# A change to a kernel

A Trainium2 kernel in raw Bass. Each change is traced through the code before it is run; then its result is given, and at the end why.

## The inputs

The reference program's inputs, by name, type and shape:

~~~text
x: float32 [16, 64, 256]
ctx_1024: float32 [16, 1601, 256]
L0_xattn_Wq: float32 [256, 1024]
L0_xattn_Wkv: float32 [256, 2048]
L0_xattn_Wo: float32 [1024, 256]
L0_xattn_ln_g: float32 [256]
L0_xattn_ln_b: float32 [256]
L0_attn_q_heads: float32 [256, 256]
L0_attn_k_heads: float32 [256, 256]
L0_attn_v_heads: float32 [256, 256]
L0_attn_output_proj: float32 [256, 256]
L0_ffn_Wgate: float32 [256, 8]
L0_ffn_bgate: float32 [8]
L0_ffn_W1: float32 [8, 256, 512]
L0_ffn_b1: float32 [8, 512]
L0_ffn_W2: float32 [8, 256, 512]
L0_ffn_b2: float32 [8, 512]
L0_ffn_Wg: float32 [8, 512, 512]
L0_ffn_bg: float32 [8, 512]
L0_ffn_Wl: float32 [8, 512, 512]
L0_ffn_bl: float32 [8, 512]
L0_ffn_W3: float32 [8, 512, 256]
L0_ffn_b3: float32 [8, 256]
~~~

## The kernel

This version passes the check below. Parts that the changes do not touch are left out, as marked.

~~~python
from contextlib import ExitStack
import concourse.bass as bass
from concourse import mybir
F32 = mybir.dt.float32
F32R = mybir.dt.float32r
U32 = mybir.dt.uint32
I32 = mybir.dt.int32
ALU = mybir.AluOpType
ACT = mybir.ActivationFunctionType
AX_X = mybir.AxisListType.X
P = 128
B, NQ, DIM = 16, 64, 256
NK = 1601
HEADS, DH = 16, 64
TOK = B * NQ
TT = TOK // P
DC = DIM // P
PAIRS = HEADS // 2
HALF = TOK // 2
UH = HEADS // 2
UQ = UH * NQ
UNITS = 2 * B
KT = -(-NK // P)
LAST = NK - (KT - 1) * P
# ... lines 25 to 31 stand in the diff
    if isinstance(value, int) and value <= 0:
        return
    eng.wait_ge(sem, value)
def rows(t):
    return LAST if t == KT - 1 else P
class LayerNorm:
    def __init__(self, nc, sb, ps, sem, tag, x, ident, halfpow, split, xn=None):
        self.nc, self.x, self.ident, self.halfpow, self.split = nc, x, ident, halfpow, split
        self.st = sb(f"{tag}_st", [P, TT, 6], F32)
        self.mv = sb(f"{tag}_mv", [P, TT, 2], F32)
        self.ve = sb(f"{tag}_ve", [P, TT], F32)
        self.rstd = sb(f"{tag}_rstd", [P, TT], F32)
        self.xn = sb(f"{tag}_xn", [P, TT, DIM], F32) if xn is None else xn
        if not split:
            self.hT = sb(f"{tag}_hT", [P, DC, TOK], F32)
        if split:
            self.hTh = sb(f"{tag}_hTh", [P, DC, TOK], F32R)
            self.hTl = sb(f"{tag}_hTl", [P, DC, TOK], F32R)
        self.ps = ps
        self.stats = sem(f"{tag}_stats")
        self.aggr = sem(f"{tag}_aggr")
        self.veps = sem(f"{tag}_veps")
        self.root = sem(f"{tag}_root")
        self.norm = sem(f"{tag}_norm")
        self.turned = sem(f"{tag}_turned")
        self.copied = sem(f"{tag}_copied")
        self.high = sem(f"{tag}_high")
        self.low = sem(f"{tag}_low")
# ... lines 60 to 100 left out
    def vector_low(self, v):
        for th in range(2):
            for c in range(DC):
                cols = slice(th * HALF, (th + 1) * HALF)
# ... lines 105 to 111 left out
def constants(nc, ident, ones, halfpow, res_x, x, zeroed, made, x_in):
    with nc.Block() as block:
        @block.gpsimd
        def _(pool):
# ... lines 116 to 119 left out
            pool.affine_select(out=ident[:, :], in_=ident[:, :], compare_op=ALU.not_equal, fill=1.0, base=0,
                               pattern=[[-1, P]], channel_multiplier=1).then_inc(made, 1)
# ... lines 122 to 128 left out
    def sem(name):
        kept.append(ctx.enter_context(nc.semaphore(name)))
        return kept[-1]
# ... lines 132 to 135 left out
class Context:
    def __init__(self, sb):
        self.raw = sb("raw", [P, KT, DIM], F32)
        self.nrm = sb("nrm", [P, KT, DIM], F32)
        self.st = sb("st", [P, KT, 6], F32)
        self.msum, self.mdif, self.vsum = (sb(n, [P, KT], F32) for n in ("msum", "mdif", "vsum"))
        self.ve, self.negmu = sb("ve", [P, KT], F32), sb("negmu", [P, KT], F32)
        self.rstd, self.shift = sb("rstd", [P, KT], F32), sb("shift", [P, KT], F32)
    def load(self, sp, ctx_in, n, t, arrived):
        sp.dma_start(self.raw[0:rows(t), t, :], ctx_in[n, t * P:t * P + rows(t), :]).then_inc(arrived, 16)
# ... lines 146 to 153 left out
    def vector_moments(self, v, c_mom, c_ve, before):
# ... lines 155 to 160 left out
        v.tensor_tensor(mdif[:, :], mdif[:, :], mdif[:, :], ALU.mult).then_inc(c_mom, 1)
        v.tensor_scalar(vsum[:, :], vsum[:, :], 1.0 / DIM, EPS, ALU.mult, ALU.add).then_inc(c_mom, 1)
        v.wait_ge(c_mom, 5 * before + 5)
        v.scalar_tensor_tensor(out=self.ve[:, :], in0=mdif[:, :], scalar=0.25, in1=vsum[:, :],
                               op0=ALU.mult, op1=ALU.add).then_inc(c_ve, 1)
    def pool_root(self, pool, halfpow, c_rstd, c_shift, before):
        pool.tensor_tensor(self.rstd[:, :], self.ve[:, :], halfpow[:, 0:KT], ALU.pow).then_inc(c_rstd, 1)
        pool.wait_ge(c_rstd, before + 1)
        pool.tensor_tensor(self.shift[:, :], self.negmu[:, :], self.rstd[:, :], ALU.mult).then_inc(c_shift, 1)
class Queries:
    def __init__(self, sb, sem):
        self.raw = sb("qr", [P, DC, UQ], F32)
        self.high = sb("qsh", [P, 2, DC, UQ], F32R)
        self.low = sb("qsl", [P, 2, DC, UQ], F32R)
        self.arrived, self.high_made, self.low_made = sem("q_in"), sem("qs_high"), sem("qs_low")
        self.stored = [sem(f"stored{n}") for n in range(STAGES)]
    def load(self, sp, QT, r, u):
        for c in range(DC):
            src = QT[u * PAIRS // 2:(u + 1) * PAIRS // 2, :, c, bass.ds(r, 1), :]
            sp.dma_start(self.raw[:, c, :].rearrange("p (k n) -> p k n", n=2 * NQ),
                         src.rearrange("k p a n -> p k (a n)")).then_inc(self.arrived, 16)
    def split_high(self, v, u, loads):
        v.wait_ge(self.arrived, 16 * DC * loads)
        v.tensor_copy(self.high[:, u], self.raw[:, :, :]).then_inc(self.high_made, 1)
    def split_low(self, v, u, loads):
# ... lines 186 to 191 stand in the diff
        sb = lambda n, s, d: ctx.enter_context(nc.sbuf_tensor(n, s, d))
        sem = collecting(nc, ctx, spent)
        bank = ctx.enter_context(nc.psum_tensor("q_banks", [P, 8, HALF], F32))
        ln = LayerNorm(nc, sb, bank[:, 0:4, :], sem, "ln1", res_x, ident, halfpow, True)
        wq = sb("wq", [P, DC, HEADS * DH], F32)
        wqh = sb("wqh", [P, DC, HEADS * DH], F32R)
        wql = sb("wql", [P, DC, HEADS * DH], F32R)
        wk = sb("wk", [P, PAIRS, DIM], F32)
        gain_row = sb("gain_row", [P, DIM], F32)
        wk_sum, wk_less = sb("wk_sum", [P, PAIRS], F32), sb("wk_less", [P, PAIRS], F32)
# ... lines 202 to 206 left out
        wq_in, wk_in = [sem(f"wq_in{j}") for j in range(CUTS)], [sem(f"wk_in{j}") for j in range(2)]
        wq_high, wq_low = sem("wq_high"), sem("wq_low")
        row_in, wk_scaled, wk_summed, wk_meaned = sem("row_in"), sem("wk_scaled"), sem("wk_summed"), sem("wk_meaned")
# ... lines 210 to 225 left out
        with nc.Block() as block:
# ... lines 227 to 341 left out
            def _(v):
# ... lines 343 to 361 left out
                def low_queries(p):
                    for th in range(2):
                        cols = slice(th * HALF, (th + 1) * HALF)
# ... lines 365 to 409 left out
SLOTS = 2 * KT
LAG = KT + 8
# ... lines 412 to 414 left out
class Step:
    def __init__(self, r, c):
        self.r, self.c = r, c
# ... lines 418 to 424 left out
    def unit(self, start):
        c = self.c - start
        if c % KT:
            return None
        r = self.r + c // SLOTS
        if isinstance(r, int) and not 0 <= r < B:
            return None
        return r, c % SLOTS // KT
# ... lines 433 to 454 left out
def clock(eng, step):
    for c in range(-2 * SLOTS, 2 * SLOTS):
        step(Step(0, c))
    with eng.Fori(2, B - 2) as r:
        for c in range(SLOTS):
            step(Step(r, c))
    for c in range(4 * SLOTS):
        step(Step(B - 2, c))
def spread(start):
    return lambda t: start + 5 * t // 3
def value_weights(cx):
    return cx.raw[:, 0:DC * HEADS * DH // DIM, :].rearrange("p a b -> p (a b)").rearrange(
        "p (c h d) -> p c h d", c=DC, h=HEADS)
def output_weights(cx):
# ... lines 469 to 475 stand in the diff
        sem = collecting(nc, ctx, spent)
        raw, nrm, st, ve, negmu, rstd, shift = cx.raw, cx.nrm, cx.st, cx.ve, cx.negmu, cx.rstd, cx.shift
        ch = sb("ch", [P, KT, DIM], F32R)
        cl = sb("cl", [P, KT, DIM], F32R)
        th = sb("th", [P, KT, DC, P], F32R)
        tl = sb("tl", [P, KT, DC, P], F32R)
        qh, ql = first.high, first.low
        s = sb("s", [P, 2, KT, UQ], F32)
        ph = sb("ph", [P, RING, UQ], F32R)
        pl = sb("pl", [P, RING, UQ], F32R)
        top = sb("top", [P, UQ], F32)
        top_col_s = sb("top_col_s", [P, 4], F32)
        turned, rnow = cx.turned, sb("rnow", [P, KT], F32)
        o = sb("o", [P, 2, DC, UQ], F32)
        score = ps("score", [P, 2, UQ])
        acc = ps("acc", [P, 2, DC, UQ])
        misc = ps("misc", [P, 2, 4, P])
# ... lines 493 to 499 stand in the diff
        q_low, stored = first.low_made, first.stored
        scored, copied, maxed = sem("scored"), sem("copied"), sem("maxed")
        top_turned, top_col, top_spread = sem("top_turned"), sem("top_col"), sem("top_spread")
        shifted, expd, p_high, p_low = sem("shifted"), sem("expd"), sem("p_high"), sem("p_low")
        counting = sem("counting")
        multiplied, drained = sem("multiplied"), sem("drained")
        slot = lambda r, u, t: SLOTS * r + KT * u + t
        unit = lambda r, u: 2 * r + u
        tile = lambda n, t: KT * n + t
        at_norm, at_high, at_low = spread(-12), spread(-11), spread(-10)
        at_turned = lambda g: at_high(TG * g) - 6
        at_raw = lambda t: spread(-11)(t) - SLOTS
        at_stats = lambda t: t - 27
        at_root = -14
        at_rows, at_rows_low = spread(LAG - KT + 1), spread(LAG - KT + 2)
        def begins(r):
# ... lines 516 to 521 stand in the diff
            @block.sync
            def _(sp):
                def step(k):
                    for n, t in later(k.context(at_raw)):
                        wait(sp, c_norm, tile(n - 2, t) + 1)
                        cx.load(sp, ctx_in, n, t, raw_in[t])
                    for n, g in later(k.groups(at_turned)):
                        wait(sp, t_low, tile(n - 1, min(TG * (g + 1), KT)))
                        cx.load_turned(sp, turned_in, turned_last, n, g, turned_arrived[g])
                    if fetched(f := k.unit(-9)):
                        r, u = f
                        if begins(r) and u == 1:
                            for i, landed in enumerate(stored):
                                sp.wait_ge(landed, 64 * len(range(i, PAIRS, STAGES)))
                        sp.wait_ge(q_low, unit(r, u))
                        first.load(sp, QT, r, u)
                    if (f := k.unit(KT + LAG + 1)):
                        r, u = f
                        sp.wait_ge(drained, unit(r, u) + 1)
                        for c in range(DC):
# ... lines 542 to 558 stand in the diff
                pool.memset(cl[:, :, 0:1].bitcast(F32), 0.0).then_inc(counting, 1)
                clear(pool, earlier)
                def step(k):
                    for n, _ in later([(n, 0) for n in k.batch(at_root)]):
                        pool.wait_ge(c_ve, 2 * n)
# ... lines 564 to 569 stand in the diff
                pe.wait_ge(counting, 2)
                def step(k):
                    if (f := k.back(0)):
                        r, u, t = f
                        if t == 0:
                            pe.wait_ge(q_low, unit(r, u) + 1)
                        if u == 0:
                            pe.wait_ge(t_low, tile(r, t) + 1)
                        wait(pe, copied, slot(r, u, t) - 1)
# ... lines 579 to 582 left out
                        m.then_inc(scored, 1)
                    if (f := k.back(LAG)):
                        r, u, t = f
                        if t == 0:
                            wait(pe, drained, unit(r, u) - 1)
                        if u == 0:
                            pe.wait_ge(r_low, tile(r, t) + 1)
                        pe.wait_ge(p_low, slot(r, u, t) + 1)
# ... lines 591 to 596 left out
                    if (f := k.unit(KT + 1)):
                        r, u = f
                        pe.wait_ge(maxed, (KT - 1) * (unit(r, u) + 1))
                        wait(pe, shifted, KT * (unit(r, u) - 1))
                        for q in range(4):
                            m = pe.transpose(misc[:, u, q, :], top[:, q * P:(q + 1) * P], ident[:, :])
                        m.then_inc(top_turned, 1)
                    if (f := k.unit(KT + 3)):
                        r, u = f
                        pe.wait_ge(top_col, unit(r, u) + 1)
# ... lines 607 to 612 stand in the diff
                def step(k):
                    for n in k.batch(0):
                        if not isinstance(n, int) or n > 0:
                            act.wait_ge(c_shift, n)
                        wait(act, copied, SLOTS * n)
                        act.activation(rnow[:, :], rstd[:, :], ACT.Copy).then_inc(rated, 1)
                    if (f := k.back(LAG - 2)):
                        r, u, t = f
                        n = rows(t)
                        act.wait_ge(expd, slot(r, u, t) + 1)
                        wait(act, multiplied, slot(r, u, t) - (RING - 2))
                        act.activation(ph[0:n, ring(t), :], s[0:n, u, t, :], ACT.Copy).then_inc(p_high, 1)
# ... lines 625 to 629 left out
                    for n, t in later(k.context(at_norm)):
                        act.wait_ge(c_shift, n)
                        wait(act, r_low, tile(n - 1, t) + 1)
                        m = rows(t)
                        act.activation(nrm[0:m, t, :], raw[0:m, t, :], ACT.Identity, bias=shift[0:m, t:t + 1],
                                       scale=rstd[0:m, t:t + 1]).then_inc(c_norm, 1)
                    if (f := k.back(0)):
                        r, u, t = f
                        n = rows(t)
                        act.wait_ge(scored, slot(r, u, t) + 1)
                        if begins(r) and u == 1 and t == 0:
                            for i, landed in enumerate(stored):
                                act.wait_ge(landed, 64 * len(range(i, PAIRS, STAGES)))
                        wait(act, p_low, slot(r - 1, u, t) + 1)
                        if u == 0 and t == 0:
                            act.wait_ge(rated, r + 1)
                        act.activation(s[0:n, u, t, :], score[0:n, slot(0, u, t) % 2, :], ACT.Copy,
                                       scale=rnow[0:n, t:t + 1]).then_inc(copied, 1)
                    for n, t in k.context(at_high):
                        g = t // TG
                        if isinstance(n, int) and n == 0:
                            act.wait_ge(turned0[g], 16)
                        else:
                            act.wait_ge(turned_arrived[g], 16 * n)
                        wait(act, scored, slot(n - 1, 1, t) + 1)
                        m = rows(t)
                        act.activation(th[:, t, :, 0:m], turned[:, t, :, 0:m], ACT.Copy).then_inc(t_high, 1)
                    if (f := k.unit(KT + LAG)):
                        r, u = f
# ... lines 659 to 664 stand in the diff
                def step(k):
                    if (f := k.unit(KT + 2)):
                        r, u = f
                        v.wait_ge(top_turned, unit(r, u) + 1)
                        wait(v, top_spread, unit(r, u))
                        v.tensor_reduce(top_col_s[:, :], misc[:, u], AX_X, ALU.max).then_inc(top_col, 1)
                    if (f := k.back(LAG - 4)):
                        r, u, t = f
                        n = rows(t)
                        if t == 0:
                            v.wait_ge(top_spread, unit(r, u) + 1)
                        v.tensor_tensor(s[0:n, u, t, :], s[0:n, u, t, :], misc[0:n, u], ALU.subtract
                                        ).then_inc(shifted, 1)
                    if (f := k.back(LAG - 1)):
# ... lines 679 to 681 left out
                        v.tensor_tensor(pl[0:n, ring(t), :], s[0:n, u, t, :], ph[0:n, ring(t), :].bitcast(F32),
                                        ALU.subtract).then_inc(p_low, 1)
                    if (f := k.back(1)):
                        r, u, t = f
                        n = rows(t)
                        if t == 1:
                            wait(v, top_turned, unit(r, u))
                            v.wait_ge(copied, slot(r, u, t) + 1)
# ... lines 690 to 694 left out
                    if fetched(f := k.unit(-5)):
                        r, u = f
                        wait(v, scored, KT * (unit(r, u) - 1))
# ... lines 698 to 709 left out
                    for n, t in k.context(at_low):
                        m = rows(t)
                        v.wait_ge(t_high, tile(n, t) + 1)
                        v.tensor_tensor(tl[:, t, :, 0:m], turned[:, t, :, 0:m], th[:, t, :, 0:m].bitcast(F32),
                                        ALU.subtract).then_inc(t_low, 1)
                    for n, t in k.context(at_rows_low):
                        m = rows(t)
                        v.wait_ge(r_high, tile(n, t) + 1)
                        v.tensor_tensor(cl[0:m, t, 1:DIM], nrm[0:m, t, 1:DIM], ch[0:m, t, 1:DIM].bitcast(F32),
                                        ALU.subtract).then_inc(r_low, 1)
                    for n, t in k.context(at_rows):
                        m = rows(t)
# ... lines 722 to 807 stand in the diff
                        j = 2 * p + t
                        pe.wait_ge(at_in[j % ATS], 16 * (j // ATS + 1))
                        for c in range(DC):
                            for hh in range(2):
                                m = pe.matmul(pv[hh * DH:(hh + 1) * DH, t, :],
                                              wf[:, c, (2 * p + hh) * DH:(2 * p + hh + 1) * DH],
# ... lines 814 to 827 stand in the diff
                    if p + 1 < PAIRS:
                        values(p + 1)
                    if p == 0:
                        pe.wait_ge(wo_low, 1)
                    for i in range(TT):
                        if i % (TT // 2) == 0:
                            pe.wait_ge(v_low, 2 * p + i // (TT // 2) + 1)
                        w = slice(i * P, (i + 1) * P)
                        m = three_passes(pe, po[:, i, :], vh[:, p % 2, w], vl[:, p % 2, w], woh[:, p, :], wol[:, p, :],
                                         p == 0 and i % 2 == 0, p == PAIRS - 1, skip_group_check=True)
                        if p == PAIRS - 1:
                            m.then_inc(out_made, 1)
                        elif i == TT - 1:
# ... lines 841 to 852 stand in the diff
                        wait(act, v_scaled, 2 * p + t)
                        act.activation(iv[:, :], pi[:, t, :], ACT.Copy).then_inc(i_copied, 1)
                        act.wait_ge(v_scaled, 2 * p + t + 1)
                        if p >= 2:
# ... lines 857 to 876 stand in the diff
                        v.wait_ge(i_copied, 2 * p + t + 1)
                        v.wait_ge(v_made, 2 * p + t + 1)
                        wait(v, v_low, 2 * p + t)
                        v.tensor_tensor(vu[:, :], pv[:, t, :], iv[:, :], ALU.mult).then_inc(v_scaled, 1)
# ... lines 881 to 891 stand in the diff
def self_attention(nc, res_x, ident, halfpow, Wqkv, WoT, XG):
    with ExitStack() as ctx:
        sb = lambda n, s, d: ctx.enter_context(nc.sbuf_tensor(n, s, d))
        sem = lambda n: ctx.enter_context(nc.semaphore(n))
        bank = ctx.enter_context(nc.psum_tensor("s_banks", [P, 8, HALF], F32))
        ln = LayerNorm(nc, sb, bank[:, 0:4, :], sem, "ln2", res_x, ident, halfpow, False)
        w = sb("w_qkv", [P, 3, DC, DIM], F32)
        wo = sb("w_so", [P, DC, DIM], F32)
        qT = sb("s_qT", [P, DC, TOK], F32)
        vb = sb("s_vb", [P, B, SPAIRS, 2 * SD], F32)
# ... lines 902 to 912 left out
        w_in, wo_in, nil_set, cleared = sem("s_w_in"), sem("s_wo_in"), sem("s_nil_set"), sem("s_cleared")
        g1, g2, g3, cast, v_zero = sem("s_g1"), sem("s_g2"), sem("s_g3"), sem("s_cast"), sem("s_v_zero")
        q_made, q_copied, k_made, k_laid = sem("s_q_made"), sem("s_q_copied"), sem("s_k_made"), sem("s_k_laid")
        k_laid0, v_made, v_laid = sem("s_k_laid0"), sem("s_v_made"), sem("s_v_laid")
        scored, topped, shifted, expd, summed, inverted, normed = (
            sem("s_scored"), sem("s_topped"), sem("s_shifted"), sem("s_expd"), sem("s_summed"), sem("s_inverted"),
            sem("s_normed"))
        turned, a_copied, o_made, o_copied, y_made, added = (sem("s_turned"), sem("s_a_copied"), sem("s_o_made"),
# ... lines 921 to 923 left out
        with nc.Block() as block:
            @block.sync
            def _(sp):
# ... lines 927 to 930 left out
                flat = XG.rearrange("(p n m) d -> p n (m d)", p=P, n=pieces)
# ... lines 932 to 936 left out
            def _(pool):
# ... lines 938 to 941 left out
                pool.affine_select(out=mine8[:, :], in_=mine8[:, :], compare_op=ALU.is_ge, fill=0.0, base=0,
                                   pattern=[[-SD, 8]], channel_multiplier=1).then_inc(g2, 1)
                pool.affine_select(out=above[:, :], in_=above[:, :], compare_op=ALU.is_ge, fill=-1e30, base=0,
                                   pattern=[[-1, NQ]], channel_multiplier=1).then_inc(g2, 1)
                pool.affine_select(out=above2[:, :], in_=above2[:, :], compare_op=ALU.is_ge, fill=-1e30, base=-NQ,
                                   pattern=[[-1, NQ]], channel_multiplier=1).then_inc(g2, 1)
                pool.wait_ge(g2, 3)
                pool.affine_select(out=mine8[:, :], in_=mine8[:, :], compare_op=ALU.is_ge, fill=0.0, base=SD - 1,
                                   pattern=[[SD, 8]], channel_multiplier=-1).then_inc(g2, 1)
# ... lines 951 to 1127 left out
            def _(v):
# ... lines 1129 to 1148 left out
                def invert(i):
                    v.wait_ge(expd, i + 1)
                    if i >= 2:
                        v.wait_ge(inverted, i - 1)
                        v.wait_ge(normed, i - 1)
                    v.tensor_reduce(tot[:, i % 2], s[:, i % 4], AX_X, ALU.add).then_inc(summed, 1)
                    v.wait_ge(summed, i + 1)
                    v.reciprocal(inv[:, i % 2], tot[:, i % 2]).then_inc(inverted, 1)
# ... lines 1157 to 1172 left out
E, F = 8, 512
FC = F // P
TOP = 2
# ... lines 1176 to 1178 left out
BIASES = 4 * FC
def route(nc, res_x, ident, ones, halfpow, Wgate, bgate, xn, share, comb, place, placef, spots, owner, earlier):
    with ExitStack() as ctx:
        sb = lambda n, s, d: ctx.enter_context(nc.sbuf_tensor(n, s, d))
        ps = lambda n, s: ctx.enter_context(nc.psum_tensor(n, s, F32))
        sem = lambda n: ctx.enter_context(nc.semaphore(n))
# ... lines 1185 to 1189 left out
        before = sb("r_before", [P, P], F32)
# ... lines 1191 to 1194 left out
        which = sb("r_which", [P, TT, 8], U32)
# ... lines 1196 to 1205 left out
        ends = sb("r_ends", [P, 4, E], F32)
        base = sb("r_base", [P, E], F32)
# ... lines 1208 to 1222 left out
        at, n = {}, 0
# ... lines 1224 to 1351 left out
def experts(nc, res_x, ident, W1, W2, Wg, Wl, W3, Bias, b3, XG, YG, xn, share, comb, place, placef, spots, owner, out):
    with ExitStack() as ctx:
        sb = lambda n, s, d: ctx.enter_context(nc.sbuf_tensor(n, s, d))
        ps = lambda n, s: ctx.enter_context(nc.psum_tensor(n, s, F32))
        sem = lambda n: ctx.enter_context(nc.semaphore(n))
# ... lines 1357 to 1362 left out
        bias = sb("e_bias", [P, 2, BIASES], F32)
# ... lines 1364 to 1382 left out
        py = ps("py", [P, MT // P, DIM])
# ... lines 1384 to 1386 left out
        x_in, bx_in, bg_in = ([sem(f"e_{n}{b}") for b in range(2)] for n in ("x_in", "bx_in", "bg_in"))
# ... lines 1388 to 1390 left out
        turned, x_high, x_low = sem("e_turned"), sem("e_x_high"), sem("e_x_low")
# ... lines 1392 to 1417 left out
        with nc.Block() as block:
# ... lines 1419 to 1482 left out
            def _(pe):
                def first(i, b, h):
# ... lines 1485 to 1546 left out
            def _(act):
                def first(i):
# ... lines 1549 to 1575 left out
                def step(i, b, h):
# ... lines 1577 to 1580 left out
                    if on(i + 1):
                        for f in range(FC):
# ... lines 1583 to 1586 left out
                            act.activation(x1[:, f % 2, :], pp[:, f, 0, :], ACT.Identity,
                                           bias=bias[:, 1 - b, f:f + 1]).then_inc(x1_done, 1)
# ... lines 1589 to 1601 left out
                    if on(i):
                        for f in range(FC):
# ... lines 1604 to 1607 left out
                            act.activation(tanh[:, f % 2, :], pp[:, f, 0, :], ACT.Tanh, scale=0.5,
                                           bias=halfg[:, b, f:f + 1]).then_inc(tanh_done, 1)
                            act.activation(g[:, f % 2, :], pp[:, f, 0, :], ACT.Identity,
                                           bias=bias[:, b, 2 * FC + f:2 * FC + f + 1]).then_inc(g_done, 1)
# ... lines 1612 to 1621 left out
            def _(v):
                def first(i):
# ... lines 1624 to 1700 left out
    with ExitStack() as ctx:
        sem = lambda n: ctx.enter_context(nc.semaphore(n))
        got = ctx.enter_context(nc.sbuf_tensor("f_got", [P, TT, TOP, DIM], F32))
        half = ctx.enter_context(nc.sbuf_tensor("f_half", [P, TOP, TT], F32))
# ... lines 1705 to 1712 left out
        with nc.Block() as block:
# ... lines 1714 to 1752 left out
            def _(sp):
                sp.dma_start(b3s[:, :], b3).then_inc(b3_in, 16)
                to = out.rearrange("b q d -> (b q) d").rearrange("(i p) d -> p i d", p=P)
                for i in range(TT):
                    sp.wait_ge(mixed, TOP * (i + 1))
                    sp.dma_start(to[:, i, :], res_x[:, i, :]).then_inc(stored, 16)
                sp.wait_ge(stored, 16 * TT)
def layer(nc, x, ctx_in, turned_in, turned_last, g_row, Wq, WkT, Wv, Wo, ln_g, ln_b, Wqkv, WoT, Wgate, bgate, W1, W2, Wg, Wl, W3, Bias, b3, out):
    scratch = lambda n, s: nc.dram_tensor(n, s, F32, kind="Internal").ap()
    QT = scratch("queries_scratch", (PAIRS, P, DC, B, 2 * NQ))
    OT = scratch("outputs_scratch", (PAIRS, P, DC, B, 2 * NQ))
    IV = scratch("inverse_scratch", (PAIRS, B, 2 * NQ))
    XG = scratch("routed_scratch", (ROWS, DIM))
    YG = scratch("expert_scratch", (ROWS, DIM))
    with ExitStack() as ctx:
        sb = lambda n, s, d: ctx.enter_context(nc.sbuf_tensor(n, s, d))
        sem = lambda n: ctx.enter_context(nc.semaphore(n))
        ident, ones, halfpow = sb("ident", [P, P], F32), sb("ones", [P, P], F32), sb("halfpow", [P, 16], F32)
        res_x = sb("res_x", [P, TT, DIM], F32)
# ... lines 1772 to 1774 left out
        x_in = [sem(f"x_in{j}") for j in range(TT // 2)]
        constants(nc, ident, ones, halfpow, res_x, x, sem("zeroed"), sem("made"), x_in)
        spent, spent2, spent3 = [], [], []
        with ExitStack() as rows_ctx:
            cx = Context(lambda n, s, d: rows_ctx.enter_context(nc.sbuf_tensor(n, s, d)))
            gain = rows_ctx.enter_context(nc.sbuf_tensor("gain", [P, DC], F32))
# ... lines 1781 to 1792 stand in the diff
        xn = sb("xn", [P, TT, DIM], F32)
        route(nc, res_x, ident, ones, halfpow, Wgate, bgate, xn, share, comb, place, placef, spots, owner, spent3)
        experts(nc, res_x, ident, W1, W2, Wg, Wl, W3, Bias, b3, XG, YG, xn, share, comb, place, placef, spots, owner, out)
def kernel(x, ctx_1024, L0_xattn_Wq, L0_xattn_Wkv, L0_xattn_Wo, L0_xattn_ln_g, L0_xattn_ln_b, L0_attn_q_heads,
           L0_attn_k_heads, L0_attn_v_heads, L0_attn_output_proj, L0_ffn_Wgate, L0_ffn_bgate, L0_ffn_W1, L0_ffn_b1,
# ... lines 1798 to 1803 left out
    turned = ctx_1024.transpose(0, 2, 1).reshape(B, DC, P, NK)
# ... lines 1805 to 1828 left out
~~~

## The check

Each version is built for the chip and then run in the instruction-level simulator with its race detector on. The run must end, and the outputs must be finite and agree with the reference within bounds. A version can fail by a data race, a semaphore race, a deadlock, NaN or inf, wrong values, a read of memory that it has not written, or a refusal by the build. The simulator fills memory that was never written with NaN and refuses most reads of bytes that still belong to an earlier tile.

## Change 1, to the kernel above

~~~diff
--- before.py
+++ after.py
@@ -25,7 +25,8 @@
 TG = 4
 GROUPS = -(-KT // TG)
 EPS = 1e-5
-STAGES, CUTS = 3, 4
+STAGES, CUTS, ATS = 3, 4, 4
+HELD = 2 * KT * DIM + HEADS * DH + 2 * P + 16 + 2 * TOK + HALF + ATS * DC * HALF * 2
 ROWS_BEHIND = {(5, 1): (0, 3), (6, 0): (3, 6), (6, 1): (6, 9), (7, 0): (9, 11), (7, 1): (11, KT)}
 SCALE = DH ** -0.5
 def wait(eng, sem, value):
@@ -186,6 +187,47 @@
         v.wait_ge(self.high_made, loads)
         v.tensor_tensor(self.low[:, u], self.raw[:, :, :], self.high[:, u].bitcast(F32), ALU.subtract
                         ).then_inc(self.low_made, 1)
+class Outputs:
+    def __init__(self, sb, sem):
+        sb("held_rows", [P, 2 * KT * DIM], F32)
+        self.first_row = sb("first_row", [P, HEADS * DH], F32)
+        self.sums, self.inverse = sb("sums", [P, P], F32), sb("parts_of_one", [P, P], F32)
+        self.gain0 = sb("gain0", [P, 16], F32)
+        self.rows = sb("ir", [PAIRS, 2, TOK], F32)
+        self.whose = sb("whose_r", [PAIRS, PAIRS // 2, P], F32R)
+        self.at = sb("at", [P, ATS, DC, B // 2, P], F32)
+        self.weights_in, self.row_in, self.folded = sem("weights_in"), sem("row_in"), sem("folded")
+        self.ones_made, self.first_cut, self.both_cut = sem("ones_made"), sem("first_cut"), sem("both_cut")
+        self.whose_made, self.row_scaled = sem("whose_made"), sem("row_scaled")
+        self.bias_made, self.bias_set = sem("bias_made"), sem("bias_set")
+        self.sums_in, self.inverted = sem("sums_in"), sem("inverted")
+        self.parts_out, self.parts_in = sem("parts_out"), sem("parts_in")
+        self.at_in = [sem(f"at_in{a}") for a in range(ATS)]
+        self.landed = [sem("o_out0"), sem("o_out1")]
+    def load(self, sp, OT, j):
+        p, t = j // 2, j % 2
+        sp.dma_start(self.at[:, j % ATS], OT[p, :, :, t * B // 2:(t + 1) * B // 2, :]).then_inc(self.at_in[j % ATS], 16)
+    def load_sums(self, sp, OT, half):
+        for p in range(half * PAIRS // 2, (half + 1) * PAIRS // 2):
+            sp.dma_start(self.sums[p * B:(p + 1) * B, :], OT[p, 0, 0]).then_inc(self.sums_in, 16)
+    def invert(self, v, half):
+        w = slice(half * P // 2, (half + 1) * P // 2)
+        v.wait_ge(self.sums_in, 16 * PAIRS // 2 * (half + 1))
+        v.reciprocal(self.inverse[w, :], self.sums[w, :]).then_inc(self.inverted, 1)
+    def store_inverse(self, sp, IV, half):
+        w = slice(half * PAIRS // 2, (half + 1) * PAIRS // 2)
+        sp.wait_ge(self.inverted, half + 1)
+        sp.dma_start(IV[w].rearrange("k b n -> (k b) n"), self.inverse[half * P // 2:(half + 1) * P // 2, :]
+                     ).then_inc(self.parts_out, 16)
+    def load_rows(self, sp, IV, half):
+        sp.wait_ge(self.parts_out, 16 * (half + 1))
+        sp.wait_ge(self.whose_made, 1)
+        for p in range(PAIRS // 2):
+            for hh in range(2):
+                r = 2 * p + hh
+                sp.dma_start(self.rows[r:r + 1, half, :].rearrange("k (b t) -> k b t", t=NQ),
+                             IV[half * PAIRS // 2 + p:half * PAIRS // 2 + p + 1, :, hh * NQ:(hh + 1) * NQ]
+                             ).then_inc(self.parts_in, 16)
 def queries(nc, res_x, x_in, ident, halfpow, Wq, WkT, QT, ctx_in, turned_in, turned_last, cx, gain, bias, ln_g, ln_b,
             g_row, gb_in, turned0, first, spent):
     with ExitStack() as ctx:
@@ -469,7 +511,8 @@
     return cx.nrm[:, 0:PAIRS, :]
 def inverse_rows(cx):
     return cx.nrm[:, PAIRS:PAIRS + 2, :].rearrange("p a b -> p (a b)")
-def attend(nc, ident, halfpow, ctx_in, turned_in, turned_last, cx, QT, OT, Wv, Wo, weights_in, turned0, first, earlier, spent):
+def attend(nc, ident, halfpow, ctx_in, turned_in, turned_last, cx, QT, OT, IV, Wv, Wo, g_row, gain, bias, turned0, first, outs,
+           earlier, spent):
     with ExitStack() as ctx:
         sb = lambda n, s, d: ctx.enter_context(nc.sbuf_tensor(n, s, d))
         ps = lambda n, s: ctx.enter_context(nc.psum_tensor(n, s, F32))
@@ -493,7 +536,7 @@
         raw_in = [sem(f"raw_in{t}") for t in range(KT)]
         turned_arrived = [sem(f"turned_in{g}") for g in range(GROUPS)]
         rated = sem("rated")
-        o_out = [sem("o_out0"), sem("o_out1")]
+        o_out, weights_in = outs.landed, outs.weights_in
         c_stats, c_mom, c_ve, c_rstd, c_shift = sem("c_stats"), sem("c_mom"), sem("c_ve"), sem("c_rstd"), sem("c_shift")
         c_norm = sem("c_norm")
         t_high, t_low, r_high, r_low = sem("t_high"), sem("t_low"), sem("r_high"), sem("r_low")
@@ -516,6 +559,8 @@
             return isinstance(r, int) and r == 0
         def fetched(f):
             return f and not (begins(f[0]) and f[1] == 0)
+        def ends(f, u):
+            return f and isinstance(f[0], int) and f == (B - 1, u)
         def later(found):
             return [f for f in found if not (isinstance(f[0], int) and f[0] == 0)]
         with nc.Block() as block:
@@ -542,17 +587,30 @@
                             dst = OT[u * PAIRS // 2:(u + 1) * PAIRS // 2, :, c, bass.ds(r, 1), :]
                             sp.dma_start(dst.rearrange("k p a n -> p k (a n)"),
                                          o[:, u, c, :].rearrange("p (k n) -> p k n", n=2 * NQ)).then_inc(o_out[u], 16)
-                        if isinstance(r, int) and r == B - 1 and u == 0:
-                            sp.wait_ge(c_norm, KT * (B - 1))
-                            sp.dma_start(value_weights(cx), Wv.rearrange("(c p) (h d) -> p c h d", p=P, d=DH)
-                                         ).then_inc(weights_in, 16)
-                            sp.wait_ge(r_low, KT * B)
-                            sp.dma_start(output_weights(cx), Wo.rearrange("(j p) d -> p j d", p=P)
-                                         ).then_inc(weights_in, 16)
+                    if ends(k.unit(KT + 1), 0):
+                        sp.wait_ge(c_norm, KT * (B - 1))
+                        sp.dma_start(value_weights(cx), Wv.rearrange("(c p) (h d) -> p c h d", p=P, d=DH)
+                                     ).then_inc(weights_in, 16)
+                    if ends(k.unit(KT + 2), 1):
+                        sp.wait_ge(scored, KT * UNITS)
+                        sp.dma_start(outs.first_row[:, :], Wv[0:1, :].broadcast_to([P, HEADS * DH])).then_inc(outs.row_in, 16)
+                        sp.dma_start(outs.gain0[:, 0:1], g_row.rearrange("(a d) -> a d", a=1)[:, 0:1].broadcast_to([P, 1])
+                                     ).then_inc(outs.row_in, 16)
+                        sp.wait_ge(r_low, KT * B)
+                        sp.dma_start(output_weights(cx), Wo.rearrange("(j p) d -> p j d", p=P)
+                                     ).then_inc(weights_in, 16)
+                    if ends(k.unit(KT + LAG + 2), 0):
+                        sp.wait_ge(o_out[0], 16 * DC * B)
+                        sp.wait_ge(p_low, SLOTS * B - KT)
+                        outs.load_sums(sp, OT, 0)
+                        for j in range(ATS):
+                            outs.load(sp, OT, j)
+                    if ends(k.unit(KT + LAG - 2), 1):
+                        outs.store_inverse(sp, IV, 0)
+                        outs.load_rows(sp, IV, 0)
                 clock(sp, step)
-                for u in range(2):
-                    sp.wait_ge(o_out[u], 16 * DC * B)
                 sp.wait_ge(weights_in, 32)
+                sp.wait_ge(outs.parts_in, 16 * PAIRS)
             @block.gpsimd
             def _(pool):
                 pool.memset(ch[:, :, 0:1].bitcast(F32), 1.0).then_inc(counting, 1)
@@ -564,6 +622,33 @@
                         wait(pool, c_norm, KT * (n - 1))
                         pool.wait_ge(rated, n)
                         cx.pool_root(pool, halfpow, c_rstd, c_shift, n - 1)
+                    if ends(k.unit(KT + 2), 1):
+                        fold()
+                def fold():
+                    picks = outs.rows[:, 0, 0:HALF]
+                    pool.wait_ge(scored, KT * UNITS)
+                    pool.memset(picks, 1.0).then_inc(outs.ones_made, 1)
+                    pool.wait_ge(outs.ones_made, 1)
+                    pool.affine_select(out=picks, in_=picks, compare_op=ALU.is_ge, fill=0.0, base=0,
+                                       pattern=[[1, HALF]], channel_multiplier=-DH).then_inc(outs.first_cut, 1)
+                    pool.wait_ge(outs.first_cut, 1)
+                    pool.affine_select(out=picks, in_=picks, compare_op=ALU.is_ge, fill=0.0, base=DH - 1,
+                                       pattern=[[-1, HALF]], channel_multiplier=DH).then_inc(outs.both_cut, 1)
+                    pool.wait_ge(outs.both_cut, 1)
+                    pool.tensor_copy(outs.whose[:, :, :], picks.rearrange("r (k j) -> r k j", k=PAIRS // 2)
+                                     ).then_inc(outs.whose_made, 1)
+                    flat = value_weights(cx).rearrange("p c h d -> p c (h d)")
+                    pool.wait_ge(outs.row_in, 32)
+                    pool.tensor_scalar(outs.first_row[:, :], outs.first_row[:, :], outs.gain0[:, 0:1], None, ALU.mult
+                                       ).then_inc(outs.row_scaled, 1)
+                    pool.wait_ge(outs.bias_made, 2)
+                    for c in range(DC):
+                        pool.tensor_scalar(flat[:, c, :], flat[:, c, :], gain[:, c:c + 1], None, ALU.mult
+                                           ).then_inc(outs.row_scaled, 1)
+                    for c in range(DC):
+                        pool.wait_ge(outs.row_scaled, c + 2)
+                        pool.tensor_tensor(flat[:, c, :], flat[:, c, :], outs.first_row[:, :], ALU.subtract
+                                           ).then_inc(outs.folded, 1)
                 clock(pool, step)
             @block.tensor
             def _(pe):
@@ -607,6 +692,15 @@
                         for q in range(4):
                             m = pe.transpose(misc[:, u, q, :], top_col_s[:, q:q + 1].broadcast_to([P, P]), ident[:, :])
                         m.then_inc(top_spread, 1)
+                    if ends(k.unit(KT + 3), 1):
+                        flat = value_weights(cx).rearrange("p c h d -> p c (h d)")
+                        pe.wait_ge(weights_in, 16)
+                        pe.wait_ge(copied, SLOTS * B)
+                        for n in range(2):
+                            for c in range(DC):
+                                m = pe.matmul(score[0:1, n, :], bias[:, c:c + 1], flat[:, c, n * UQ:(n + 1) * UQ],
+                                              start=c == 0, stop=c == DC - 1)
+                            m.then_inc(outs.bias_made, 1)
                 clock(pe, step)
             @block.scalar
             def _(act):
@@ -659,6 +753,10 @@
                         act.wait_ge(multiplied, KT * (unit(r, u) + 1))
                         wait(act, o_out[u], 16 * DC * r)
                         act.activation(o[:, u], acc[:, u], ACT.Copy).then_inc(drained, 1)
+                    if ends(k.unit(KT + LAG - 3), 1):
+                        act.wait_ge(outs.folded, DC)
+                        act.wait_ge(outs.bias_made, 2)
+                        act.activation(value_weights(cx).rearrange("p c h d -> p c (h d)")[0:1, 0, :], score[0:1, :, :], ACT.Copy).then_inc(outs.bias_set, 1)
                 clock(act, step)
             @block.vector
             def _(v):
@@ -722,86 +820,50 @@
                         wait(v, c_norm, tile(n - 1, t) + 1)
                         wait(v, multiplied, slot(n - 1, 1, t) + 1)
                         v.tensor_copy(ch[0:m, t, 1:DIM], nrm[0:m, t, 1:DIM]).then_inc(r_high, 1)
+                    if ends(k.unit(KT + LAG - 4), 1):
+                        outs.invert(v, 0)
                 clock(v, step)
-def project_out(nc, res_x, cx, gain, bias, ones, OT, IV, earlier, spent):
+def project_out(nc, res_x, cx, OT, IV, outs, earlier, spent):
     with ExitStack() as ctx:
         sb = lambda n, s, d: ctx.enter_context(nc.sbuf_tensor(n, s, d))
         ps = lambda n, s: ctx.enter_context(nc.psum_tensor(n, s, F32))
         sem = collecting(nc, ctx, spent)
-        wv, wo = value_weights(cx), output_weights(cx)
-        wf = sb("wf", [P, DC, HEADS * DH], F32)
+        wo, at, at_in = output_weights(cx), outs.at, outs.at_in
+        wf = value_weights(cx).rearrange("p c h d -> p c (h d)")
+        sb("held", [P, HELD], F32)
         woh = sb("woh", [P, PAIRS, DIM], F32R)
         wol = sb("wol", [P, PAIRS, DIM], F32R)
-        at = sb("at", [P, ATS, DC, B // 2, 2 * NQ], F32)
         vh = sb("vh", [P, 2, TOK], F32R)
         vl = sb("vl", [P, 2, TOK], F32R)
-        whose_r = sb("whose_r", [HEADS, PAIRS, 2 * DH], F32R)
-        sums, parts_of_one = sb("sums", [P, 2 * NQ], F32), sb("parts_of_one", [P, 2 * NQ], F32)
-        ir, irh, irl = sb("ir", [HEADS, TOK], F32), sb("irh", [HEADS, TOK], F32R), sb("irl", [HEADS, TOK], F32R)
+        irh, irl = sb("irh", [PAIRS, 2, TOK], F32R), sb("irl", [PAIRS, 2, TOK], F32R)
         vu, iv = sb("vu", [P, HALF], F32), inverse_rows(cx)
         pv = ps("pv", [P, 2, HALF])
         pi = ps("pi", [P, 2, HALF])
         po = ps("po", [P, TT, DIM])
-        ones_made, first_cut, both_cut, whose_made = sem("ones_made"), sem("first_cut"), sem("both_cut"), sem("whose_made")
-        sums_in, inverted, parts_out, parts_in = sem("sums_in"), sem("inverted"), sem("parts_out"), sem("parts_in")
         parts_high, parts_low = sem("parts_high"), sem("parts_low")
         i_made, i_copied, v_scaled = sem("i_made"), sem("i_copied"), sem("v_scaled")
         wo_high, wo_low = sem("wo_high"), sem("wo_low")
-        at_in = [sem(f"at_in{a}") for a in range(ATS)]
         v_made, v_high, v_low, out_made, added = (sem("v_made"), sem("v_high"), sem("v_low"), sem("out_made"),
                                                   sem("added"))
         out_used = sem("out_used")
-        first_made, bias_made, folded, bias_set = sem("first_made"), sem("bias_made"), sem("folded"), sem("bias_set")
-        flat = wv.rearrange("p c h d -> p c (h d)")
         with nc.Block() as block:
             @block.sync
             def _(sp):
-                for p in range(PAIRS):
-                    sp.dma_start(sums[p * B:(p + 1) * B, :], OT[p, 0, 0]).then_inc(sums_in, 16)
-                for p in range(PAIRS):
-                    for t in range(2):
-                        j = 2 * p + t
-                        if j == 2:
-                            sp.wait_ge(inverted, 1)
-                            sp.dma_start(IV.rearrange("k b n -> (k b) n"), parts_of_one[:, :]).then_inc(parts_out, 16)
-                            sp.wait_ge(parts_out, 16)
-                            sp.wait_ge(whose_made, 1)
-                            for hh in range(2):
-                                sp.dma_start(ir[hh * PAIRS:(hh + 1) * PAIRS, :].rearrange("k (b t) -> k b t", t=NQ),
-                                             IV[:, :, hh * NQ:(hh + 1) * NQ]).then_inc(parts_in, 16)
-                        if j >= ATS:
-                            sp.wait_ge(v_made, j - ATS + 1)
-                        sp.dma_start(at[:, j % ATS], OT[p, :, :, t * B // 2:(t + 1) * B // 2, :]
-                                     ).then_inc(at_in[j % ATS], 16)
+                sp.wait_ge(outs.landed[1], 16 * DC * B)
+                outs.load_sums(sp, OT, 1)
+                for j in range(ATS, 2 * PAIRS):
+                    if j == 6:
+                        outs.store_inverse(sp, IV, 1)
+                    if j == 8:
+                        outs.load_rows(sp, IV, 1)
+                    sp.wait_ge(v_made, j - ATS + 1)
+                    outs.load(sp, OT, j)
             @block.gpsimd
             def _(pool):
-                pool.memset(ir[:, :], 1.0).then_inc(ones_made, 1)
-                pool.wait_ge(ones_made, 1)
-                pool.affine_select(out=ir[:, :], in_=ir[:, :], compare_op=ALU.is_ge, fill=0.0, base=0,
-                                   pattern=[[1, HEADS * DH]], channel_multiplier=-DH).then_inc(first_cut, 1)
-                pool.wait_ge(first_cut, 1)
-                pool.affine_select(out=ir[:, :], in_=ir[:, :], compare_op=ALU.is_ge, fill=0.0, base=DH - 1,
-                                   pattern=[[-1, HEADS * DH]], channel_multiplier=DH).then_inc(both_cut, 1)
-                pool.wait_ge(both_cut, 1)
-                pool.tensor_copy(whose_r.rearrange("r k (h j) -> r h k j", h=2),
-                                 ir.rearrange("r (h k j) -> r h k j", h=2, k=PAIRS)).then_inc(whose_made, 1)
                 clear(pool, earlier)
             @block.tensor
             def _(pe):
-                for n in range(2):
-                    cols = slice(n * HALF, (n + 1) * HALF)
-                    pe.matmul(pv[:, n, :], gain[0:1, 0:1].broadcast_to([1, P]), flat[0:1, 0, cols],
-                              start=True, stop=True).then_inc(first_made, 1)
-                for n in range(2):
-                    cols = slice(n * HALF, (n + 1) * HALF)
-                    for c in range(DC):
-                        m = pe.matmul(po[0:1, 2 * n:2 * n + 2, :], bias[:, c:c + 1], flat[:, c, cols],
-                                      start=c == 0, stop=c == DC - 1)
-                    m.then_inc(bias_made, 1)
                 def values(p):
-                    if p == 0:
-                        pe.wait_ge(folded, 2 * DC)
-                        pe.wait_ge(bias_set, 1)
                     for t in range(2):
                         if p >= 1:
                             pe.wait_ge(v_scaled, 2 * (p - 1) + t + 1)
@@ -814,14 +876,15 @@
                                               at[:, j % ATS, c, :, hh * NQ:(hh + 1) * NQ],
                                               start=c == 0, stop=c == DC - 1)
                         m.then_inc(v_made, 1)
+                    half, k = p // (PAIRS // 2), p % (PAIRS // 2)
                     for t in range(2):
-                        if p == 0 and t == 0:
-                            pe.wait_ge(parts_low, 1)
+                        if k == 0 and t == 0:
+                            pe.wait_ge(parts_low, half + 1)
                         if p >= 1:
                             pe.wait_ge(i_copied, 2 * (p - 1) + t + 1)
                         cols = slice(t * HALF, (t + 1) * HALF)
-                        pe.matmul(pi[:, t, :], whose_r[:, p, :], irl[:, cols], start=True, stop=False)
-                        pe.matmul(pi[:, t, :], whose_r[:, p, :], irh[:, cols], start=False, stop=True
+                        pe.matmul(pi[:, t, :], outs.whose[:, k, :], irl[:, half, cols], start=True, stop=False)
+                        pe.matmul(pi[:, t, :], outs.whose[:, k, :], irh[:, half, cols], start=False, stop=True
                                   ).then_inc(i_made, 1)
                 values(0)
                 for p in range(PAIRS):
@@ -841,12 +904,11 @@
                             m.then_inc(out_used, 1)
             @block.scalar
             def _(act):
+                def high_parts(half):
+                    act.wait_ge(outs.parts_in, 16 * PAIRS * (half + 1))
+                    act.activation(irh[:, half, :], outs.rows[:, half, :], ACT.Copy).then_inc(parts_high, 1)
+                high_parts(0)
                 act.activation(woh[:, :, :], wo[:, :, :], ACT.Copy).then_inc(wo_high, 1)
-                act.wait_ge(folded, 2)
-                act.wait_ge(bias_made, 2)
-                act.activation(wf[0:1, 0, :], po[0:1, 0:4, :], ACT.Copy).then_inc(bias_set, 1)
-                act.wait_ge(parts_in, 32)
-                act.activation(irh[:, :], ir[:, :], ACT.Copy).then_inc(parts_high, 1)
                 for p in range(PAIRS):
                     for t in range(2):
                         act.wait_ge(i_made, 2 * p + t + 1)
@@ -857,20 +919,18 @@
                             act.wait_ge(out_used, p - 1)
                         act.activation(vh[:, p % 2, t * HALF:(t + 1) * HALF], vu[:, :], ACT.Copy
                                        ).then_inc(v_high, 1)
+                    if p == 2:
+                        high_parts(1)
             @block.vector
             def _(v):
-                for c in range(DC):
-                    for n in range(2):
-                        cols = slice(n * HALF, (n + 1) * HALF)
-                        v.wait_ge(first_made, n + 1)
-                        v.scalar_tensor_tensor(out=wf[:, c, cols], in0=flat[:, c, cols], scalar=gain[:, c:c + 1],
-                                               in1=pv[:, n, :], op0=ALU.mult, op1=ALU.subtract).then_inc(folded, 1)
-                v.wait_ge(sums_in, 16 * PAIRS)
-                v.reciprocal(parts_of_one[:, :], sums[:, :]).then_inc(inverted, 1)
+                def low_parts(half):
+                    v.wait_ge(parts_high, half + 1)
+                    v.tensor_tensor(irl[:, half, :], outs.rows[:, half, :], irh[:, half, :].bitcast(F32), ALU.subtract
+                                    ).then_inc(parts_low, 1)
+                low_parts(0)
+                outs.invert(v, 1)
                 v.wait_ge(wo_high, 1)
                 v.tensor_tensor(wol[:, :, :], wo[:, :, :], woh[:, :, :].bitcast(F32), ALU.subtract).then_inc(wo_low, 1)
-                v.wait_ge(parts_high, 1)
-                v.tensor_tensor(irl[:, :], ir[:, :], irh[:, :].bitcast(F32), ALU.subtract).then_inc(parts_low, 1)
                 for p in range(PAIRS):
                     for t in range(2):
                         cols = slice(t * HALF, (t + 1) * HALF)
@@ -881,11 +941,12 @@
                         v.wait_ge(v_high, 2 * p + t + 1)
                         v.tensor_tensor(vl[:, p % 2, cols], vu[:, :], vh[:, p % 2, cols].bitcast(F32),
                                         ALU.subtract).then_inc(v_low, 1)
+                    if p == 2:
+                        low_parts(1)
                 for i in range(TT):
                     v.wait_ge(out_made, (i | 1) + 1)
                     v.tensor_tensor(res_x[:, i, :], res_x[:, i, :], po[:, i, :], ALU.add).then_inc(added, 1)
                 v.wait_ge(added, TT)
-ATS = 4
 SH, SD = 16, 16
 SPAIRS = SH // 2
 SG = 4
@@ -1781,12 +1842,14 @@
             bias = rows_ctx.enter_context(nc.sbuf_tensor("bias", [P, DC], F32))
             turned0 = [sem(f"turned0_{g}") for g in range(GROUPS)]
             first = Queries(lambda n, s, d: rows_ctx.enter_context(nc.sbuf_tensor(n, s, d)), sem)
-            with nc.sbuf_tensor("turned", [P, KT, DC, P], F32) as cx.turned:
-                queries(nc, res_x, x_in, ident, halfpow, Wq, WkT, QT, ctx_in, turned_in, turned_last, cx, gain, bias,
-                        ln_g, ln_b, g_row, sem("gb_in"), turned0, first, spent)
-                attend(nc, ident, halfpow, ctx_in, turned_in, turned_last, cx, QT, OT, Wv, Wo, sem("weights_in"),
-                       turned0, first, spent, spent2)
-            project_out(nc, res_x, cx, gain, bias, ones, OT, IV, spent2, spent3)
+            cx.turned = rows_ctx.enter_context(nc.sbuf_tensor("turned", [P, KT, DC, P], F32))
+            queries(nc, res_x, x_in, ident, halfpow, Wq, WkT, QT, ctx_in, turned_in, turned_last, cx, gain, bias,
+                    ln_g, ln_b, g_row, sem("gb_in"), turned0, first, spent)
+            with ExitStack() as late:
+                outs = Outputs(lambda n, s, d: late.enter_context(nc.sbuf_tensor(n, s, d)), sem)
+            attend(nc, ident, halfpow, ctx_in, turned_in, turned_last, cx, QT, OT, IV, Wv, Wo, g_row, gain, bias, turned0, first,
+                   outs, spent, spent2)
+            project_out(nc, res_x, cx, OT, IV, outs, spent2, spent3)
         self_attention(nc, res_x, ident, halfpow, Wqkv, WoT, XG)
         comb = sb("comb", [P, TT, E], F32)
         placef, spots = sb("placef", [P, TOP, TT], F32), sb("spots", [P, MT], F32)
~~~

### Trace

1. Hunks in diff order.
 - Header: `ATS` moves up and `HELD` is new.
 - `Outputs`: SBUF handles opened in `late` and closed before `attend`, plus 20 semaphores from the layer's `sem`.
 - `attend`, SP: Wv load at `ends(k.unit(KT + 1), 0)`. `first_row`, `gain0` and Wo at `ends(k.unit(KT + 2), 1)`. Sums and `at` at `KT + LAG + 2`, inverse rows at `KT + LAG - 2`.
 - `attend`, Pool: `fold`. PE: bias matmuls into `score`. ACT: bias row into the weights. V: `invert(v, 0)`.
 - `project_out`: folding removed, inverse rows split in two halves, `held` placeholder.
 - `layer`: `turned` lives until `rows_ctx` closes.

2. Layout. KT=13, DIM=256, UQ=512, HALF=512. Counted in floats from the point where `late` opened, `attend` has ch 0–3328, cl to 6656, th to 9984, tl to 13312, s[u=0] to 19968, s[u=1] to 26624.
 `Outputs` has held_rows 0–6656, first_row to 7680, sums to 7808, inverse to 7936, gain0 to 7952, rows to 10000, whose to 10512, at to 18704. HELD = 6656+1024+256+16+2048+512+8192 = 18704, which agrees. So first_row through whose lie in th/tl, and `at` lies in tl and s[u=0]. This holds if freed space is handed out again in order, as the placeholders intend.

3. Are th and tl dead when first written? SP and Pool both use `wait_ge(scored, KT * UNITS)` = 416, the last score. PE read th and tl before that, and V's read of th precedes PE's `t_low` wait. Ordered.

4. Is s[u=0] dead before `outs.load`? SP waits `p_low, SLOTS * B - KT` = 403, and slot (15,0,12) is the 403rd. `p_low` follows V's final read `s[0:n, u, t, :] - ph`, and ACT's `p_high` comes before it. SP also waits `o_out[0]` at 16*2*16=512, which is every u=0 store. The sums therefore read stored data.

5. `picks`: the two selects keep 0 ≤ col − 64r ≤ 63 on 8 partitions, so `whose[r,k,j]` is 1 where r = 2k + j//64. `load_rows` puts r = 2p+hh in the same order. It waits `whose_made` before overwriting `picks`. Eight DMAs give 128, and `16 * PAIRS` = 128. `sums_in` needs 64 for half 0, and its four DMAs give 64. All of these counts match.

6. Progress, with steps counted from the start of batch 15. SP asks for Wv at step 14; `c_norm` 13*15 finishes near step 8. SP's step 28 waits for `r_low` 208, produced near step 30 by V. V needs PE's `top_turned` (step 27) and `top_spread` (step 29, issued before the new PE block).
 PE at step 29 needs `weights_in` from step 14 and `copied` 416, whose last slot is at step 25. Pool needs `bias_made` 2, and ACT at step 44 needs `folded`. V inverts at 43 after the SP loads of step 36, and SP stores at 45. No cycle appears.

7. PE's new wait. The code is `pe.wait_ge(weights_in, 16)` followed by matmuls reading `flat`, the Wv image in `cx.raw`. Which increments can meet 16? There are two DMAs on this semaphore: Wv with `.then_inc(weights_in, 16)` at step 14, and Wo, also `.then_inc(weights_in, 16)`, at step 28.
 Before this change the only printed wait on the pair was `sp.wait_ge(weights_in, 32)`, which both must fill. Now 16 is meant to name Wv alone.

8. Is Wo's issue held until Wv has landed? SP's waits between them are `scored` 416, `r_low` 208 and those of the ordinary steps: `drained`, raised by ACT after `multiplied`. `scored` comes from PE before its step 29, `r_low` from V. None depends on Wv's bytes, and SP never waits `weights_in` at 16.
 Is Wo's issue held until PE has passed its wait? SP's step 28 names nothing that PE raises after that wait. Neither order exists.

9. Could the queue supply the order? Both are SP DMAs. The Trainium skill's DMA page says completion is not FIFO per issuing engine, and that two DMAs in flight sharing one semaphore can fill each other's count before the first has landed. So 16 can be reached by Wo's increments mixed with Wv's, while PE reads Wv bytes not yet arrived. Fourteen steps normally separate the issues, so values would usually be right, but nothing in the code makes that an ordering.

10. Do the other new counters share this form? `row_in` is waited at 32, both DMAs. `at_in` has one semaphore per slot, and a refill follows `v_made, j - ATS + 1`. `parts_in` half 0 is waited by SP before the attend block ends, ahead of half 1. `parts_out` is waited in turn on SP. `sums_in` half 1 is issued in the next block. Only `weights_in` at 16 is ambiguous.

11. Fold arithmetic and operands. PE reads `flat` before Pool scales it, through `bias_made, 2`. Pool waits `row_scaled, c + 2` before each subtraction, covering first_row and cut c. ACT writes row 0 after `folded, DC`. Pool touches only SBUF; ACT reads `score`. `score` is free through `copied`, and its two 512-float halves are one bank each.

12. Dropped waits. `o_out` is no longer awaited at the end of `attend`. `project_out` waits `outs.landed[1]` before the second sums. Whether `vu` or other new tiles overlap an unfinished store from `o[:, 1]` depends on `RING`, whose line is left out. With RING 4, `vu` ends at 31504, below `o[:, 1]` near 32277. No verdict rests here. `outs` semaphores are not in `spent2`, so `clear` does not touch them.

13. Weighing. The layout, counts and progress trace cleanly. The one fault on printed lines is step 8: PE's wait for 16 can be met by either of two unordered 16-increments. It exists on every build and is met in the last batch of `attend`, before `project_out`. The race detector is expected to report it as a semaphore race; a data race on `cx.raw` is the second reading of the same fault.

Verdict before the run: it fails with a semaphore race (chance of passing: 14 in 100).

### Result

The version failed with a semaphore race.

~~~text
SemaphoreRace: SP (I-1463) increments semaphore 154:weights_in from 16 to 32 and is not ordered after PE (I-3713)'s wait for it >= 16, which can be met by SP (I-1455) (incremented it to 16) and also by this update: on hardware the wait may pass after either.
~~~

## Trying a fix

Step 8 of the trace found this, and step 9 said why queue order does not help. I-1455 is SP's Wv load, which brings 154:weights_in to 16; I-1463 is SP's Wo load, 16 to 32; I-3713 is PE's new wait. Wo needs to be issued after Wv's 16 has landed.

~~~diff
--- before.py
+++ after.py
@@ -598,4 +598,5 @@
                                      ).then_inc(outs.row_in, 16)
                         sp.wait_ge(r_low, KT * B)
+                        sp.wait_ge(weights_in, 16)
                         sp.dma_start(output_weights(cx), Wo.rearrange("(j p) d -> p j d", p=P)
                                      ).then_inc(weights_in, 16)
~~~

SP now issues Wo only after all 16 increments of Wv, so Wo's increments are ordered after those that PE's wait counts, and `flat` has arrived. The wait cannot block: Wv is issued earlier and needs nothing from PE's block. The total stays 32, and no semaphore or space is added. The printed counts of `row_in`, `sums_in`, `parts_out` and `parts_in` hold. What remains is a hidden fault in the reused space or left-out lines; passing is likelier than not. Chance of passing: 77 in 100.

The patched version passed the check.

The run confirms that SP's wait for 16 ahead of the Wo load closes the race; the patched version was not run on a chip. The patch cures the fault and gives up the overlap of Wo's issue with a Wv load still in flight. The forecast's "needs nothing from PE's block" holds only for the new bias block: Wv waits for `c_norm`, which rests on PE's earlier work through `r_low` and `multiplied`.

## Why change 1 failed

An increment that a wait for at least a count did not count is safe when it is ordered after the wait, or after the increments that the wait counted. The race detector enforced the rule here, and the Trainium skill's DMA page gives the chip's side of it.

On a chip the old order could feed PE bytes of `cx.raw` not yet loaded; fourteen clock steps make this unlikely (not run). Before the change, the wait for 32 needed both loads.

The trace in hindsight. The verdict before the run was right, and steps 7 to 9 decide it.

Step 1's "plus 20 semaphores" is right: `Outputs` makes 3+3+2+2+2+2 = 14 single ones, 4 in `at_in` and 2 in `landed`, which is 20.

Recounted: `HELD` 18704, `scored` 416, `p_low` 403, `o_out[0]` 512, `parts_in` 128, `sums_in` 64.

Step 12 leaned on the unprinted `RING`, and step 2 on how freed space is handed out. The patched version keeps those lines and passes, so neither doubt led to a failure under this check.

To carry over. When a change adds a wait for part of a semaphore's total, list every instruction that raises that semaphore and check that each increment which the wait does not count is ordered after the wait, or after the increments that the wait counts.
